# Tokeniser setup: a coefficient sum moved from the Vector engine to GpSimd, with its step names and waits; and a new power-of-two scale for the fp16 weight split

A Trainium2 kernel in raw Bass, reviewed for correctness before it was run.

## The reference

~~~python
import numpy as np
import jax
import jax.numpy as jnp
def _softmax(x, axis=-1):
    return jax.nn.softmax(x, axis=axis)
def _gelu(x):
    return jax.nn.gelu(x, approximate=True)
def _silu(x):
    return jax.nn.silu(x)
def _sigmoid(x):
    return jax.nn.sigmoid(x)
def _layernorm(x, axis=-1, eps=1e-05):
    m = jnp.mean(x, axis=axis, keepdims=True)
    v = jnp.var(x, axis=axis, keepdims=True)
    return (x - m) / jnp.sqrt(v + eps)
def _scatter_add(tgt, idx, src, axis=0):
    return tgt.at[idx].add(src)
def _segment_sum(src, seg, n):
    return jax.ops.segment_sum(src, seg, n)
kernel_name = 'mk_early_fusion_d1_tok_img2048_r4_1f2298'
def setup_inputs(seed: int=0):
    np.random.seed(seed)
    _w = jnp.asarray
    def _rec_inputs():
        import jax
        import jax.numpy as jnp
        _rk = jax.random.key(seed)
        x = -0.00178296 + 0.498989 * jax.random.normal(jax.random.fold_in(_rk, 1), (8, 256, 64, 2), jnp.float32)
        txt = 1.28965e-05 + 0.02 * jax.random.normal(jax.random.fold_in(_rk, 2), (8, 128, 512), jnp.float32)
        return (x, txt)
    x, txt = _rec_inputs()
    def _L0_tok_setup():
        import jax, jax.numpy as jnp
        import numpy as np
        H, N, CCH, LLEN = (256, 64, 1, 512)
        key = jax.random.key(seed)
        k1, k2 = jax.random.split(key, 2)
        log_dt = jax.random.uniform(k1, (H,), jnp.float32, float(np.log(0.001)), float(np.log(0.1)))
        C = 0.5 * jax.random.normal(k2, (CCH, H, N, 2), jnp.float32)
        log_w_real = jnp.full((H, N), float(np.log(0.5)), jnp.float32)
        w_imag = jnp.broadcast_to(np.pi * jnp.arange(N, dtype=jnp.float32), (H, N)) + jnp.zeros((H, N), jnp.float32)
        return {'C': C, 'log_dt': log_dt, 'log_w_real': log_w_real, 'w_imag': w_imag, 'L': LLEN}
    _L0_tok_all = _L0_tok_setup()
    _L0_tok_in = {k: v for k, v in _L0_tok_all.items() if k in ('log_dt', 'log_w_real', 'w_imag')}
    del _L0_tok_all
    def _L0_attn_setup():
        import jax, jax.numpy as jnp
        import numpy as np
        B, T, D_MODEL = (4, 1024, 512)
        D_LATENT = 128
        D_COMP = 64
        THETA = 10000.0
        LN_EPS = 1e-05
        def _rope_tables(seq_len: int, dim: int):
            inv_freq = 1.0 / THETA ** (jnp.arange(0, dim, 2, dtype=jnp.float32) / dim)
            freqs = jnp.arange(seq_len, dtype=jnp.float32)[:, None] * inv_freq[None, :]
            cos = jnp.concatenate([jnp.cos(freqs), jnp.cos(freqs)], axis=-1)
            sin = jnp.concatenate([jnp.sin(freqs), jnp.sin(freqs)], axis=-1)
            return (cos, sin)
        def _rotate_half(x):
            x1, x2 = jnp.split(x, 2, axis=-1)
            return jnp.concatenate([-x2, x1], axis=-1)
        key = jax.random.key(seed)
        ks = jax.random.split(key, 8)
        s = 0.02
        return {'x': jax.random.normal(ks[0], (B, T, D_MODEL), dtype=jnp.float32), 'W_to_kv': jax.random.normal(ks[1], (D_LATENT, D_MODEL), dtype=jnp.float32) * s, 'W_compress': jax.random.normal(ks[2], (D_COMP, D_LATENT), dtype=jnp.float32) * s, 'ln_gamma': jnp.ones((D_COMP,), dtype=jnp.float32), 'ln_beta': jnp.zeros((D_COMP,), dtype=jnp.float32), 'W_q_comp': jax.random.normal(ks[3], (D_COMP, D_COMP), dtype=jnp.float32) * s, 'W_kv_comp': jax.random.normal(ks[4], (2 * D_COMP, D_COMP), dtype=jnp.float32) * s, 'W_comp2lat': jax.random.normal(ks[5], (D_LATENT, D_COMP), dtype=jnp.float32) * s, 'W_out_res': jnp.zeros((D_MODEL, D_LATENT), dtype=jnp.float32), 'b_out_res': jnp.zeros((D_MODEL,), dtype=jnp.float32)}
    _L0_attn_all = _L0_attn_setup()
    _L0_attn_in = {k: v for k, v in _L0_attn_all.items() if k in ('W_to_kv', 'W_compress', 'ln_gamma', 'ln_beta', 'W_q_comp', 'W_kv_comp', 'W_comp2lat', 'W_out_res', 'b_out_res')}
    del _L0_attn_all
    def _L0_ffn_setup():
        import jax, jax.numpy as jnp
        import numpy as np
        N_EXPERTS = 8
        TOP_K = 2
        N_GROUP = 4
        TOPK_GROUP = 2
        ROUTED_SCALE = 1.0
        def _group_limited_topk(scores):
            T, N = scores.shape
            E = N // N_GROUP
            group_scores = scores.reshape(T, N_GROUP, E).max(axis=-1)
            _, gidx = jax.lax.top_k(group_scores, TOPK_GROUP)
            gmask = jax.nn.one_hot(gidx, N_GROUP, dtype=scores.dtype).sum(1)
            smask = jnp.repeat(gmask, E, axis=1)
            masked = jnp.where(smask > 0, scores, jnp.zeros((), scores.dtype))
            topk_w, topk_i = jax.lax.top_k(masked, TOP_K)
            return (topk_w, topk_i)
        key = jax.random.key(seed)
        ks = jax.random.split(key, 8)
        B, S, H, F, FS, N = (2, 256, 512, 352, 704, N_EXPERTS)
        std = jnp.float32(0.02)
        return {'hidden_states': jax.random.normal(ks[0], (B, S, H), jnp.float32), 'gate_weight': jax.random.normal(ks[1], (N, H), jnp.float32) * std, 'gate_w': jax.random.normal(ks[2], (N, F, H), jnp.float32) * std, 'up_w': jax.random.normal(ks[3], (N, F, H), jnp.float32) * std, 'down_w': jax.random.normal(ks[4], (N, H, F), jnp.float32) * std, 'sh_gate_w': jax.random.normal(ks[5], (FS, H), jnp.float32) * std, 'sh_up_w': jax.random.normal(ks[6], (FS, H), jnp.float32) * std, 'sh_down_w': jax.random.normal(ks[7], (H, FS), jnp.float32) * std}
    _L0_ffn_all = _L0_ffn_setup()
    _L0_ffn_in = {k: v for k, v in _L0_ffn_all.items() if k in ('gate_weight', 'gate_w', 'up_w', 'down_w', 'sh_gate_w', 'sh_up_w', 'sh_down_w')}
    del _L0_ffn_all
    return {'x': x, 'txt': txt, 'L0_tok_log_dt': _L0_tok_in['log_dt'], 'L0_tok_log_w_real': _L0_tok_in['log_w_real'], 'L0_tok_w_imag': _L0_tok_in['w_imag'], 'L0_attn_W_to_kv': _L0_attn_in['W_to_kv'], 'L0_attn_W_compress': _L0_attn_in['W_compress'], 'L0_attn_ln_gamma': _L0_attn_in['ln_gamma'], 'L0_attn_ln_beta': _L0_attn_in['ln_beta'], 'L0_attn_W_q_comp': _L0_attn_in['W_q_comp'], 'L0_attn_W_kv_comp': _L0_attn_in['W_kv_comp'], 'L0_attn_W_comp2lat': _L0_attn_in['W_comp2lat'], 'L0_attn_W_out_res': _L0_attn_in['W_out_res'], 'L0_attn_b_out_res': _L0_attn_in['b_out_res'], 'L0_ffn_gate_weight': _L0_ffn_in['gate_weight'], 'L0_ffn_gate_w': _L0_ffn_in['gate_w'], 'L0_ffn_up_w': _L0_ffn_in['up_w'], 'L0_ffn_down_w': _L0_ffn_in['down_w'], 'L0_ffn_sh_gate_w': _L0_ffn_in['sh_gate_w'], 'L0_ffn_sh_up_w': _L0_ffn_in['sh_up_w'], 'L0_ffn_sh_down_w': _L0_ffn_in['sh_down_w']}
def reference(x, txt, L0_tok_log_dt, L0_tok_log_w_real, L0_tok_w_imag, L0_attn_W_to_kv, L0_attn_W_compress, L0_attn_ln_gamma, L0_attn_ln_beta, L0_attn_W_q_comp, L0_attn_W_kv_comp, L0_attn_W_comp2lat, L0_attn_W_out_res, L0_attn_b_out_res, L0_ffn_gate_weight, L0_ffn_gate_w, L0_ffn_up_w, L0_ffn_down_w, L0_ffn_sh_gate_w, L0_ffn_sh_up_w, L0_ffn_sh_down_w):
    import jax
    import jax.numpy as jnp
    def _L0_tok_ref(C, log_dt, log_w_real, w_imag, L):
        import jax, jax.numpy as jnp
        import numpy as np
        H, N, CCH, LLEN = (256, 64, 1, 512)
        dt = jnp.exp(log_dt)
        Cc = C[..., 0] + 1j * C[..., 1]
        w = -jnp.exp(log_w_real) + 1j * w_imag
        dtA = w * dt[:, None]
        K = dtA[:, :, None] * jnp.arange(L)
        Cm = Cc * (jnp.exp(dtA) - 1.0) / w
        K = jnp.einsum('chn,hnl->chl', Cm, jnp.exp(K))
        return 2 * K.real
    def _L0_attn_ref(x, W_to_kv, W_compress, ln_gamma, ln_beta, W_q_comp, W_kv_comp, W_comp2lat, W_out_res, b_out_res):
        import jax, jax.numpy as jnp
        import numpy as np
        B, T, D_MODEL = (4, 1024, 512)
        D_LATENT = 128
        D_COMP = 64
        THETA = 10000.0
        LN_EPS = 1e-05
        def _rope_tables(seq_len: int, dim: int):
            inv_freq = 1.0 / THETA ** (jnp.arange(0, dim, 2, dtype=jnp.float32) / dim)
            freqs = jnp.arange(seq_len, dtype=jnp.float32)[:, None] * inv_freq[None, :]
            cos = jnp.concatenate([jnp.cos(freqs), jnp.cos(freqs)], axis=-1)
            sin = jnp.concatenate([jnp.sin(freqs), jnp.sin(freqs)], axis=-1)
            return (cos, sin)
        def _rotate_half(x):
            x1, x2 = jnp.split(x, 2, axis=-1)
            return jnp.concatenate([-x2, x1], axis=-1)
        Bx, Tx, _ = x.shape
        dc = W_compress.shape[0]
        kv_latent = x @ W_to_kv.T
        c = kv_latent @ W_compress.T
        mu = jnp.mean(c, axis=-1, keepdims=True)
        var = jnp.mean((c - mu) ** 2, axis=-1, keepdims=True)
        ch = (c - mu) * jax.lax.rsqrt(var + LN_EPS) * ln_gamma + ln_beta
        q = ch @ W_q_comp.T
        kv = ch @ W_kv_comp.T
        k, v = jnp.split(kv, 2, axis=-1)
        cos, sin = _rope_tables(Tx, dc)
        q = q * cos + _rotate_half(q) * sin
        k = k * cos + _rotate_half(k) * sin
        scale = 1.0 / jnp.sqrt(jnp.float32(dc))
        scores = jnp.einsum('btd,bsd->bts', q, k) * scale
        causal = jnp.tril(jnp.ones((Tx, Tx), dtype=bool))
        scores = jnp.where(causal[None], scores, jnp.float32(-1e+30))
        attn = jax.nn.softmax(scores, axis=-1)
        o = jnp.einsum('bts,bsd->btd', attn, v)
        z = o @ W_comp2lat.T
        out = z @ W_to_kv + z @ W_out_res.T + b_out_res
        return out
    def _L0_ffn_ref(hidden_states, gate_weight, gate_w, up_w, down_w, sh_gate_w, sh_up_w, sh_down_w):
        import jax, jax.numpy as jnp
        import numpy as np
        N_EXPERTS = 8
        TOP_K = 2
        N_GROUP = 4
        TOPK_GROUP = 2
        ROUTED_SCALE = 1.0
        def _group_limited_topk(scores):
            T, N = scores.shape
            E = N // N_GROUP
            group_scores = scores.reshape(T, N_GROUP, E).max(axis=-1)
            _, gidx = jax.lax.top_k(group_scores, TOPK_GROUP)
            gmask = jax.nn.one_hot(gidx, N_GROUP, dtype=scores.dtype).sum(1)
            smask = jnp.repeat(gmask, E, axis=1)
            masked = jnp.where(smask > 0, scores, jnp.zeros((), scores.dtype))
            topk_w, topk_i = jax.lax.top_k(masked, TOP_K)
            return (topk_w, topk_i)
        B, S, H = hidden_states.shape
        h = hidden_states.reshape(-1, H)
        logits = h.astype(jnp.float32) @ gate_weight.astype(jnp.float32).T
        scores = jax.nn.softmax(logits, axis=-1)
        topk_w, topk_i = _group_limited_topk(scores)
        topk_w = (topk_w * ROUTED_SCALE).astype(h.dtype)
        wmat = (jax.nn.one_hot(topk_i, N_EXPERTS, dtype=topk_w.dtype) * topk_w[..., None]).sum(axis=1)
        g = jnp.einsum('th,nfh->ntf', h, gate_w)
        u = jnp.einsum('th,nfh->ntf', h, up_w)
        e = jnp.einsum('ntf,nhf->nth', jax.nn.silu(g) * u, down_w)
        routed = jnp.einsum('nth,tn->th', e, wmat)
        sg = h @ sh_gate_w.T
        su = h @ sh_up_w.T
        shared = jax.nn.silu(sg) * su @ sh_down_w.T
        return (routed + shared).reshape(B, S, H)
    h = _L0_tok_ref(x, L0_tok_log_dt, L0_tok_log_w_real, L0_tok_w_imag, 512)
    h = jnp.concatenate([h, txt], axis=1)
    h = h + _L0_attn_ref(_layernorm(h, axis=-1), L0_attn_W_to_kv, L0_attn_W_compress, L0_attn_ln_gamma, L0_attn_ln_beta, L0_attn_W_q_comp, L0_attn_W_kv_comp, L0_attn_W_comp2lat, L0_attn_W_out_res, L0_attn_b_out_res)
    h = h + _L0_ffn_ref(_layernorm(h, axis=-1), L0_ffn_gate_weight, L0_ffn_gate_w, L0_ffn_up_w, L0_ffn_down_w, L0_ffn_sh_gate_w, L0_ffn_sh_up_w, L0_ffn_sh_down_w)
    return h
_drawn_inputs = setup_inputs
def setup_inputs(seed=0):
    import zlib
    import numpy as np
    out = dict(_drawn_inputs(seed))
    spreads = {'L0_tok_log_w_real': (-0.6931471824645996, 0.2),
     'L0_attn_ln_gamma': (1.0, 0.6),
     'L0_attn_ln_beta': (0.0, 0.1),
     'L0_attn_W_out_res': (0.0, 0.1),
     'L0_attn_b_out_res': (0.0, 0.1)}
    factors = {'L0_attn_W_q_comp': 8.0}
    for name, (base, spread) in spreads.items():
        noise = np.random.default_rng([zlib.crc32(name.encode()), seed]).standard_normal(out[name].shape)
        drawn = base * np.exp(spread * noise) if base else spread * noise
        out[name] = jnp.asarray(drawn.astype(out[name].dtype))
    for name, factor in factors.items():
        out[name] = (out[name] * factor).astype(out[name].dtype)
    return out
~~~

## The kernel before

This version passed the check below.

Parts that the change does not touch are left out, as marked.

~~~python
from contextlib import ExitStack
import concourse.bass as bass
import numpy as np
from concourse import mybir
F32 = mybir.dt.float32
I32 = mybir.dt.int32
U32 = mybir.dt.uint32
F16 = mybir.dt.float16
ALU = mybir.AluOpType
ACT = mybir.ActivationFunctionType
AX = mybir.AxisListType
P = 128
B, H, N, D = 8, 256, 64, 512
TXT = 128
S = H + TXT
TB = S // P
NT = B * TB
ROWS = B * S
DC = 64
E, EG = 8, 4
F = 352
KC = D // P
FCH = [(0, P), (P, P), (2 * P, F - 2 * P)]
BLK = 2 * KC * F + len(FCH) * D
NSH = 2
NB = NSH + E
SLOT_TILES = (2 * ROWS + E * (P - 1)) // P
HALF = N
PW, AW = 64, 8
HC = 32
NCHUNK = H // HC
LN_EPS = 1e-5
SCALE = DC**-0.5
MAGIC = 1.5 * 2.0**23
TWO_PI = 2 * np.pi
NEG = -1.0e30
WORK = 8640
X_SCALE = 2.0**11
W_SCALE = 2.0**10
TOP = 2.0**15
TINY = 2.0**-60
PIECES = 8
PIECE = BLK // PIECES
EARLY_BLOCKS = B // 2
class Steps:
    def __init__(self, sem, names, looped=False):
        self.sem, self.names, self.looped, self.done = sem, list(names), looped, 0
        assert len(set(self.names)) == len(self.names)
    def at(self, name, i=0):
        n = self.names.index(name) + 1
        if not self.looped:
            return n
        return (i + 1) * len(self.names) + n
    def last(self, i=0):
        return self.done if not self.looped else (i + 1) * len(self.names) + self.done
    def turn(self):
        self.done = 0
    def now(self, name):
        assert self.names[self.done % len(self.names)] == name, (name, self.names[self.done % len(self.names)])
        self.done += 1
        return self.sem
def columns(items):
    cols, at = {}, 0
    for name, width in items:
        cols[name] = (at, at + width)
        at += width
    return cols, at
EARLY, NEARLY = columns([
    ("iota_b", PW), ("iota_a", AW), ("iota_al", AW), ("phase", 1), ("phase_rad", 1), ("half_pi", 1),
    ("half_pi_low", 1), ("low", 1), ("high", 1),
])
ROPE, NROPE = columns([("cos", S), ("sin", S), ("mask", P)])
LATE, NLATE = columns([
    ("ident", P), ("before", P), ("ones", P), ("rank_g", EG), ("rank_e", E), ("one_e", E), ("slot_tile", SLOT_TILES), ("token", NT), ("scan", E * NT), ("minus_half", NT), ("w_scale", 1),
])
PAR, NPAR = columns([
    ("to_kv", D), ("compress_T", DC), ("out_res_T", D), ("lat_2", 2 * DC), ("q", P), ("q_rot", P), ("k", P),
    ("k_rot", P), ("v", P), ("gamma", 1), ("beta", 1), ("bias", D),
])
SIN_PI = 3.1415925
LIM = 0.5 - 2e-7
C1 = 6.28125
C2 = round((TWO_PI - C1) * 2**21) / 2**21
C3 = 2 * np.pi - C1 - C2
LN2_HIGH = 11357 / 16384
def fill(cols, n, values):
    t = np.zeros((P, n), np.float32)
    for name, value in values.items():
        a, b = cols[name]
        t[:, a:b] = value if np.ndim(value) == 0 else np.asarray(value, np.float64).reshape(-1, b - a)
    return t
def early_table():
    real = (np.arange(P) < HALF)[:, None]
# ... lines 94 to 109 left out
def late_table():
    p = np.arange(P)[:, None]
    return fill(LATE, NLATE, {
        "ident": np.eye(P), "before": p < np.arange(P)[None, :], "ones": 1.0,
        "rank_g": EG - np.arange(EG), "rank_e": E - np.arange(E), "one_e": 1.0,
        "slot_tile": np.arange(SLOT_TILES), "token": np.arange(NT)[None, :] * P + p,
        "scan": np.tile(np.arange(NT) > 0, E), "minus_half": -0.5, "w_scale": W_SCALE,
    })
def pad_table():
    pad = np.zeros((P, SLOT_TILES, 2), np.uint32)
    pad[:, :, 0] = ROWS + np.arange(P)[:, None]
    return pad.reshape(P, -1)
def build(nc, a):
    with ExitStack() as ctx:
        def sb(name, shape, dt=F32):
            return ctx.enter_context(nc.sbuf_tensor(name, shape, dt))
        def sem(name):
            return ctx.enter_context(nc.semaphore(name))
        def steps(name, names, looped=False):
            return Steps(sem(name), names, looped)
        big = sb("big", [P, NB * BLK])
        work = sb("work", [P, WORK])
        early = sb("early", [P, NEARLY])
        late = sb("late", [P, NLATE])
        gate_T = sb("gate_T", [P, KC * E])
        PS = ctx.enter_context(nc.psum_tensor("PS", [P, 8, 512], F32))
        def cut(tile, at, *dims):
            n = int(np.prod(dims))
            v = tile[:, at:at + n]
            if len(dims) == 1:
                return v
            names = "abcd"[:len(dims)]
            return v.rearrange(f"p ({' '.join(names)}) -> p {' '.join(names)}", **dict(zip(names, dims)))
        def ec(name):
            return early[:, EARLY[name][0]:EARLY[name][1]]
        def lc(name):
            return late[:, LATE[name][0]:LATE[name][1]]
        ident = lc("ident")
        HT0 = NB * BLK - NT * D
        htok = cut(big, HT0, NT, D)
        Q = H * AW
        Y = cut(big, 0, B * AW, P)
        U, V, ZR, ZI, KR = (cut(big, 4 * Q + k * Q, Q) for k in range(5))
        T = [cut(big, HT0 + k * Q, Q) for k in range(2)]
        G1 = [cut(big, HT0 + (2 + k) * Q, Q) for k in range(2)]
        G2 = [cut(big, HT0 + (4 + k) * Q, Q) for k in range(2)]
        SA = [cut(work, k * H, H) for k in range(16)]
        MAG = [cut(work, 16 * H + k * Q, Q) for k in range(2)]
        POW = [cut(big, 4 * Q + 5 * Q + NPAR + NROPE + k * Q, Q) for k in range(2)]
        assert 4 * Q + 5 * Q + NPAR + NROPE + 2 * Q <= HT0
        CR, CI, TZ, GR, GI, MZ = T[0], T[1], G1[0], G1[1], G2[0], G2[1]
        A1, A2, B1, B2 = (cut(big, k * Q, Q) for k in range(4))
        assert Q == HC * PW
        s_early, s_dt, s_w, s_c, s_late, s_txt = (sem(n) for n in ("s_early", "s_dt", "s_w", "s_c", "s_late", "s_txt"))
        set_v = steps("set_v", [
            "xk", "xk2", "xf", "xf2", "xnum", "xden", "xrec", "xe", "xbits", "x", "rho", "s", "k", "k2", "s1", "s2", "s3", "r", "r2", "kz", "kz2", "rz", "den", "rden", "em", "sh2",
            "emsh", "t2", "er", "t3", "ei", "im2", "p1", "p2", "p3", "Dr", "p4", "p5", "p6", "Di", "al0", "al1",
            "be0", "be1", "A1", "A2", "U", "kI", "gI", "cI", "kR", "gR", "cR", "ZR", "ZI"])
        set_a = steps("set_a", ["xt", "th", "sh", "ch", "mz", "sinI", "sinR"])
        set_g = steps("set_g", ["a2", "b2", "m2", "mz", "tz", "B1", "B2", "V"])
        tok_v = steps("tok_v", ["t0", "k0", "g0", "ang0", "k1", "g1", "ang1", "G1_0", "P0", "G1_1", "P1"], True)
        tok_a = steps("tok_a", ["exp0", "exp1", "sin0", "sin1"], True)
        tok_e = steps("tok_e", ["ev0a", "ev0b", "ev1a", "ev1b"], True)
        tok_g = steps("tok_g", ["rb0", "t1", "rb1", "G2_0", "G2_1"], True)
        tok_p = steps("tok_p", ["mm0a", "mm0b", "mm1a", "mm1b"], True)
        TURNS = NCHUNK // 2
        tr_p = steps("tr_p", [f"bank{k}" for k in range(2 * B)])
        tr_v = steps("tr_v", [f"bank{k}" for k in range(0, 2 * B, 2)])
        tr_a = steps("tr_a", [f"bank{k}" for k in range(1, 2 * B, 2)])
        DT, EW, WI, RHO, S_, R, KS, RZ, SH, CH, TH, X1, X2, X3, X4, X5 = SA
        AL, BE = SH, CH
        XX, XK, XF, XTH = (cut(work, k * H, 2 * H) for k in (0, 4, 6, 8))
        def tok_sync(sp):
            sp.dma_start(cut(work, 0, 2 * H), a["dt_w"]).then_inc(s_dt, 16)
            sp.dma_start(WI, a["w_imag"]).then_inc(s_w, 16)
            sp.dma_start(early[:], a["early"]).then_inc(s_early, 16)
            sp.dma_start(CR, a["c_real"]).then_inc(s_c, 16)
            sp.dma_start(CI, a["c_imag"]).then_inc(s_c, 16)
            sp.dma_start(late[:], a["late"]).then_inc(s_late, 16)
            attn_sync(sp)
            sp.wait_ge(tok_p.sem, tok_p.at("mm1b", TURNS - 1))
            sp.dma_start(htok[:, 2::3, :], a["txt"]).then_inc(s_txt, 16)
        def tok_scalar(act):
            act.wait_ge(set_v.sem, set_v.at("xf2"))
            act.activation(XTH, XF, ACT.Tanh, scale=0.5).then_inc(set_a.now("xt"), 1)
            act.wait_ge(set_v.sem, set_v.at("rho"))
            act.activation(TH, RHO, ACT.Tanh, scale=0.5).then_inc(set_a.now("th"), 1)
            act.wait_ge(set_v.sem, set_v.at("r2"))
            act.wait_ge(s_early, 16)
            act.activation(SH, R, ACT.Sin, scale=SIN_PI).then_inc(set_a.now("sh"), 1)
            act.activation(CH, R, ACT.Sin, scale=SIN_PI, bias=ec("half_pi_low")).then_inc(set_a.now("ch"), 1)
            act.wait_ge(set_g.sem, set_g.at("mz"))
            act.activation(MZ, MZ, ACT.Exp).then_inc(set_a.now("mz"), 1)
            act.wait_ge(set_v.sem, set_v.at("cI"))
            act.activation(GI, GI, ACT.Sin, scale=-TWO_PI).then_inc(set_a.now("sinI"), 1)
            act.wait_ge(set_v.sem, set_v.at("cR"))
            act.activation(GR, GR, ACT.Sin, scale=-TWO_PI, bias=ec("half_pi")).then_inc(set_a.now("sinR"), 1)
            act.sem_inc(tok_a.sem, len(tok_a.names))
            act.sem_inc(tok_e.sem, len(tok_e.names))
            def leave(i, u):
                for x in range(2):
                    act.wait_ge(tok_p.sem, tok_p.at(f"mm{u}{'ab'[x]}", i - 1))
                    act.activation(
                        Y[:, :, bass.ds(i * 32 + (u * 16 + x * 8 - 32), 8)],
                        PS[:, 2 * u + x, :].rearrange("p (h c) -> p c h", h=8), ACT.Copy,
                    ).then_inc(tok_e.now(f"ev{u}{'ab'[x]}"), 1)
            def turn(i):
                for u in range(2):
                    act.wait_ge(tok_g.sem, tok_g.at(f"rb{u}", i))
                    act.activation(MAG[u], MAG[u], ACT.Exp).then_inc(tok_a.now(f"exp{u}"), 1)
                if not isinstance(i, int):
                    leave(i, 0)
                for u in range(2):
                    act.wait_ge(tok_v.sem, tok_v.at(f"ang{u}", i))
                    act.activation(T[u], T[u], ACT.Sin, scale=-TWO_PI, bias=ec("phase_rad")).then_inc(tok_a.now(f"sin{u}"), 1)
                if not isinstance(i, int):
                    leave(i, 1)
            turn(0)
            with act.Fori(1, TURNS) as i:
                turn(i)
            leave(TURNS, 0)
            leave(TURNS, 1)
            for k in range(1, 2 * B, 2):
                act.wait_ge(tr_p.sem, tr_p.at(f"bank{k}"))
                act.activation(tr_out(k), tr_in(k), ACT.Copy).then_inc(tr_a.now(f"bank{k}"), 1)
        def tr_out(k):
            c, a0 = k // 2, (k % 2) * 4
            return htok[:, 3 * c:3 * c + 2, a0 * PW:(a0 + 4) * PW].rearrange("p t (a b) -> p t a b", b=PW)
        def tr_in(k):
            return PS[:, 4 + k % 4, :].rearrange("p (a t b) -> p t a b", a=4, t=2)
        def over_b(x):
            return x.unsqueeze(2).broadcast_to([P, HC, PW])
        def tok_gpsimd(pool):
            pool.wait_ge(set_v.sem, set_v.at("x"))
            pool.tensor_tensor(X4, EW, EW, ALU.mult).then_inc(set_g.now("a2"), 1)
            pool.wait_ge(s_w, 16)
            pool.tensor_tensor(X5, WI, WI, ALU.mult).then_inc(set_g.now("b2"), 1)
            pool.wait_ge(set_g.sem, set_g.at("b2"))
            pool.tensor_tensor(X4, X4, X5, ALU.add).then_inc(set_g.now("m2"), 1)
            pool.wait_ge(set_v.sem, set_v.at("rho"))
            pool.wait_ge(s_early, 16)
            pool.tensor_tensor(
                MZ.rearrange("p (h a) -> p h a", a=AW), RHO.unsqueeze(2).broadcast_to([P, H, AW]),
                ec("iota_a").unsqueeze(1).broadcast_to([P, H, AW]), ALU.mult).then_inc(set_g.now("mz"), 1)
            pool.wait_ge(set_v.sem, set_v.at("rz"))
            pool.tensor_tensor(
                TZ.rearrange("p (h a) -> p h a", a=AW), RZ.unsqueeze(2).broadcast_to([P, H, AW]),
                ec("iota_al").unsqueeze(1).broadcast_to([P, H, AW]), ALU.mult).then_inc(set_g.now("tz"), 1)
            pool.wait_ge(set_v.sem, set_v.at("be1"))
            pool.wait_ge(s_c, 32)
            pool.tensor_tensor(hc(B1), hc(CR), BE.unsqueeze(2).broadcast_to([P, H, B]), ALU.mult).then_inc(set_g.now("B1"), 1)
            pool.tensor_tensor(hc(B2), hc(CI), AL.unsqueeze(2).broadcast_to([P, H, B]), ALU.mult).then_inc(set_g.now("B2"), 1)
            pool.wait_ge(set_g.sem, set_g.at("B2"))
            pool.tensor_tensor(V, B1, B2, ALU.subtract).then_inc(set_g.now("V"), 1)
            pool.sem_inc(tok_g.sem, len(tok_g.names))
            pool.wait_ge(set_v.sem, set_v.at("ZI"))
            pool.wait_ge(set_g.sem, set_g.at("V"))
            with pool.Fori(0, TURNS) as i:
                for u in range(2):
                    if u == 1:
                        pool.wait_ge(tok_v.sem, tok_v.at("P1", i - 1))
                        pool.tensor_tensor(
                            T[1].rearrange("p (h b) -> p h b", b=PW), over_b(R[:, bass.ds(i * 64 + HC, HC)]),
                            ec("iota_b").unsqueeze(1).broadcast_to([P, HC, PW]), ALU.mult).then_inc(tok_g.now("t1"), 1)
                    pool.wait_ge(tok_v.sem, tok_v.at(f"P{u}", i - 1))
                    pool.tensor_tensor(
                        MAG[u].rearrange("p (h b) -> p h b", b=PW), over_b(RHO[:, bass.ds(i * 64 + u * 32, HC)]),
                        ec("iota_b").unsqueeze(1).broadcast_to([P, HC, PW]), ALU.mult).then_inc(tok_g.now(f"rb{u}"), 1)
                for u in range(2):
                    pool.wait_ge(tok_p.sem, tok_p.at(f"mm{u}b", i - 1))
                    pool.tensor_tensor(hca(G2[u]), chunk_c(V, i, u), chunk_a(ZI, i, u), ALU.mult).then_inc(
                        tok_g.now(f"G2_{u}"), 1)
        def hc(x):
            return x.rearrange("p (h c) -> p h c", c=B)
        def hca(x):
            return x.rearrange("p (h c a) -> p h c a", c=B, a=AW)
        def chunk_c(x, i, u):
            return hc(x)[:, bass.ds(i * 64 + u * 32, HC), :].unsqueeze(3).broadcast_to([P, HC, B, AW])
        def chunk_a(x, i, u):
            return x.rearrange("p (h a) -> p h a", a=AW)[:, bass.ds(i * 64 + u * 32, HC), :].unsqueeze(2).broadcast_to(
                [P, HC, B, AW])
        def tok_vector(dve):
            v = nc.vector
            def own():
                dve.wait_ge(set_v.sem, set_v.last())
            act_done = lambda name: dve.wait_ge(set_a.sem, set_a.at(name))
            dve.wait_ge(s_dt, 16)
            v.tensor_scalar(XK, XX, 1 / np.log(2), MAGIC, ALU.mult, ALU.add).then_inc(set_v.now("xk"), 1)
            own()
            v.tensor_scalar(XK, XK, MAGIC, -126.0, ALU.subtract, ALU.max).then_inc(set_v.now("xk2"), 1)
            own()
            v.scalar_tensor_tensor(XF, XK, -LN2_HIGH, XX, ALU.mult, ALU.add).then_inc(set_v.now("xf"), 1)
            own()
            v.scalar_tensor_tensor(XF, XK, -(np.log(2) - LN2_HIGH), XF, ALU.mult, ALU.add).then_inc(set_v.now("xf2"), 1)
            act_done("xt")
            own()
            v.tensor_scalar(XX, XTH, 1.0, None, ALU.add).then_inc(set_v.now("xnum"), 1)
            own()
            v.tensor_scalar(XF, XTH, -1.0, 1.0, ALU.mult, ALU.add).then_inc(set_v.now("xden"), 1)
            own()
            v.reciprocal(XF, XF).then_inc(set_v.now("xrec"), 1)
            own()
            v.tensor_tensor(XX, XX, XF, ALU.mult).then_inc(set_v.now("xe"), 1)
            own()
            v.tensor_scalar(XTH.bitcast(I32), XK, 127.0, 2.0**23, ALU.add, ALU.mult).then_inc(set_v.now("xbits"), 1)
            own()
            v.tensor_tensor(XX, XX, XTH, ALU.mult).then_inc(set_v.now("x"), 1)
            own()
            v.scalar_tensor_tensor(RHO, EW, -1.0, DT, ALU.mult, ALU.mult).then_inc(set_v.now("rho"), 1)
# ... lines 319 to 336 left out
            own()
            v.scalar_tensor_tensor(RZ, R, float(PW), KS, ALU.mult, ALU.subtract).then_inc(set_v.now("rz"), 1)
            act_done("th")
            own()
            v.tensor_scalar(X1, TH, -1.0, 1.0, ALU.mult, ALU.add).then_inc(set_v.now("den"), 1)
            own()
            v.reciprocal(X1, X1).then_inc(set_v.now("rden"), 1)
            own()
            v.scalar_tensor_tensor(TH, TH, 2.0, X1, ALU.mult, ALU.mult).then_inc(set_v.now("em"), 1)
            act_done("ch")
            own()
            v.scalar_tensor_tensor(X1, SH, 2.0, SH, ALU.mult, ALU.mult).then_inc(set_v.now("sh2"), 1)
            own()
            v.tensor_tensor(X2, TH, X1, ALU.mult).then_inc(set_v.now("emsh"), 1)
            own()
            v.tensor_tensor(X2, TH, X2, ALU.subtract).then_inc(set_v.now("t2"), 1)
            own()
            v.tensor_tensor(X2, X2, X1, ALU.subtract).then_inc(set_v.now("er"), 1)
            own()
            v.scalar_tensor_tensor(X3, SH, 2.0, CH, ALU.mult, ALU.mult).then_inc(set_v.now("t3"), 1)
            own()
            v.scalar_tensor_tensor(X3, TH, 1.0, X3, ALU.add, ALU.mult).then_inc(set_v.now("ei"), 1)
            dve.wait_ge(set_g.sem, set_g.at("m2"))
            own()
            v.reciprocal(X4, X4).then_inc(set_v.now("im2"), 1)
            own()
            v.tensor_tensor(X1, X3, WI, ALU.mult).then_inc(set_v.now("p1"), 1)
            own()
            v.tensor_tensor(X5, X2, EW, ALU.mult).then_inc(set_v.now("p2"), 1)
            own()
            v.tensor_tensor(X1, X1, X5, ALU.subtract).then_inc(set_v.now("p3"), 1)
            own()
            v.scalar_tensor_tensor(X1, X1, 2.0, X4, ALU.mult, ALU.mult).then_inc(set_v.now("Dr"), 1)
            own()
            v.tensor_tensor(X3, X3, EW, ALU.mult).then_inc(set_v.now("p4"), 1)
            own()
            v.tensor_tensor(X2, X2, WI, ALU.mult).then_inc(set_v.now("p5"), 1)
            own()
            v.tensor_tensor(X3, X3, X2, ALU.add).then_inc(set_v.now("p6"), 1)
            own()
            v.scalar_tensor_tensor(X2, X3, -2.0, X4, ALU.mult, ALU.mult).then_inc(set_v.now("Di"), 1)
            own()
            v.tensor_copy(AL[0:HALF], X1[0:HALF]).then_inc(set_v.now("al0"), 1)
            own()
            v.tensor_scalar(AL[HALF:P], X2[HALF:P], -1.0, None, ALU.mult).then_inc(set_v.now("al1"), 1)
            own()
            v.tensor_scalar(BE[0:HALF], X2[0:HALF], -1.0, None, ALU.mult).then_inc(set_v.now("be0"), 1)
            own()
            v.tensor_scalar(BE[HALF:P], X1[HALF:P], -1.0, None, ALU.mult).then_inc(set_v.now("be1"), 1)
            own()
            dve.wait_ge(s_c, 32)
            v.tensor_tensor(hc(A1), hc(CR), AL.unsqueeze(2).broadcast_to([P, H, B]), ALU.mult).then_inc(set_v.now("A1"), 1)
            own()
            v.tensor_tensor(hc(A2), hc(CI), BE.unsqueeze(2).broadcast_to([P, H, B]), ALU.mult).then_inc(set_v.now("A2"), 1)
            own()
            v.tensor_tensor(U, A1, A2, ALU.add).then_inc(set_v.now("U"), 1)
            dve.wait_ge(s_early, 16)
            own()
            dve.wait_ge(set_g.sem, set_g.at("tz"))
            for x, g, quarter in (("I", GI, 0.0), ("R", GR, 0.25)):
                v.tensor_scalar(KR, TZ, quarter, MAGIC, ALU.add, ALU.add).then_inc(set_v.now("k" + x), 1)
                own()
                v.scalar_tensor_tensor(g, KR, MAGIC, TZ, ALU.subtract, ALU.subtract).then_inc(set_v.now("g" + x), 1)
                own()
                v.tensor_scalar(g, g, quarter - LIM, quarter + LIM, ALU.max, ALU.min).then_inc(set_v.now("c" + x), 1)
            act_done("sinR")
            own()
            v.tensor_tensor(ZR, MZ, GR, ALU.mult).then_inc(set_v.now("ZR"), 1)
            own()
            v.tensor_tensor(ZI, MZ, GI, ALU.mult).then_inc(set_v.now("ZI"), 1)
            dve.sem_inc(tok_v.sem, len(tok_v.names))
            own()
            dve.wait_ge(set_g.sem, set_g.at("V"))
            with dve.Fori(0, TURNS) as i:
                for u in range(2):
                    if u == 0:
                        dve.wait_ge(tok_v.sem, tok_v.at("P0", i - 1))
                        v.tensor_tensor(
                            T[0].rearrange("p (h b) -> p h b", b=PW), over_b(R[:, bass.ds(i * 64, HC)]),
                            ec("iota_b").unsqueeze(1).broadcast_to([P, HC, PW]), ALU.mult).then_inc(tok_v.now("t0"), 1)
                        dve.wait_ge(tok_v.sem, tok_v.at("t0", i))
                    else:
                        dve.wait_ge(tok_g.sem, tok_g.at("t1", i))
                        dve.wait_ge(tok_v.sem, tok_v.at("g0", i))
                    v.tensor_scalar(KR, T[u], ec("phase"), MAGIC, ALU.add, ALU.add).then_inc(tok_v.now(f"k{u}"), 1)
                    dve.wait_ge(tok_v.sem, tok_v.at(f"k{u}", i))
                    v.scalar_tensor_tensor(T[u], KR, MAGIC, T[u], ALU.subtract, ALU.subtract).then_inc(
                        tok_v.now(f"g{u}"), 1)
                    dve.wait_ge(tok_v.sem, tok_v.at(f"g{u}", i))
                    v.tensor_scalar(T[u], T[u], ec("low"), ec("high"), ALU.max, ALU.min).then_inc(tok_v.now(f"ang{u}"), 1)
                for u in range(2):
                    dve.wait_ge(tok_p.sem, tok_p.at(f"mm{u}b", i - 1))
                    v.tensor_tensor(hca(G1[u]), chunk_c(U, i, u), chunk_a(ZR, i, u), ALU.mult).then_inc(
                        tok_v.now(f"G1_{u}"), 1)
                    dve.wait_ge(tok_a.sem, tok_a.at(f"sin{u}", i))
                    v.tensor_tensor(POW[u], MAG[u], T[u], ALU.mult).then_inc(tok_v.now(f"P{u}"), 1)
            dve.wait_ge(s_late, 16)
            for k in range(0, 2 * B, 2):
                dve.wait_ge(tr_p.sem, tr_p.at(f"bank{k}"))
                v.tensor_copy(tr_out(k), tr_in(k)).then_inc(tr_v.now(f"bank{k}"), 1)
        def tok_tensor(pe):
            pe.sem_inc(tok_p.sem, len(tok_p.names))
            with pe.Fori(0, TURNS) as i:
                for u in range(2):
                    pe.wait_ge(tok_v.sem, tok_v.at(f"P{u}", i))
                    pe.wait_ge(tok_g.sem, tok_g.at(f"G2_{u}", i))
                    for x in range(2):
                        pe.wait_ge(tok_e.sem, tok_e.at(f"ev{u}{'ab'[x]}", i - 1))
                        for hr in range(8):
                            for half in range(2):
                                h = half * 16 + x * 8 + hr
                                out = PS[HALF * half:HALF * (half + 1), 2 * u + x, hr * 64:(hr + 1) * 64]
                                lhsT = POW[u][:, h * PW:(h + 1) * PW]
                                pe.matmul(out, lhsT, G1[u][:, h * 64:(h + 1) * 64], start=True, stop=False)
                                mm = pe.matmul(out, lhsT, G2[u][:, h * 64:(h + 1) * 64], start=False, stop=True)
                        mm.then_inc(tok_p.now(f"mm{u}{'ab'[x]}"), 1)
            pe.wait_ge(s_late, 16)
            pe.wait_ge(tok_e.sem, tok_e.at("ev1b", TURNS - 1))
            for k in range(2 * B):
                if k >= 4:
                    t = tr_v if k % 2 == 0 else tr_a
                    pe.wait_ge(t.sem, t.at(f"bank{k - 4}"))
                for x in range(4):
                    mm = pe.transpose(PS[:, 4 + k % 4, x * P:(x + 1) * P], Y[:, 4 * k + x, :], ident)
                mm.then_inc(tr_p.now(f"bank{k}"), 1)
        AT0 = 4 * Q + 5 * Q
        at_next = [AT0]
# ... lines 464 to 469 left out
        WCC, WSUM, WO = alloc(KC, DC), alloc(D), alloc(D)
        XN = [alloc(D) for _ in range(2)]
        XNT = [alloc(D) for _ in range(2)]
        CN, CH_T, QR, KROT, TQ, TK, VS, OT = alloc(3, 2 * DC), alloc(S), alloc(S), alloc(S), alloc(S), alloc(S), alloc(3, P), alloc(S)
        PR = [alloc(6 * P) for _ in range(2)]
        PT = [alloc(6 * P) for _ in range(2)]
        CSQ = TQ.rearrange("p (a b) -> p a b", a=3)
# ... lines 477 to 481 left out
        ST, MEAN, RS = small(NT, 6), small(NT), small(NT)
        CSUM, CVAR, CRS = small(6), small(6), small(6)
        NMAX, NMS, SUM, RSUM = small(2, 3), small(2, 3), small(2, 3), small(2, 3)
# ... lines 485 to 488 left out
        P_AT = [0, P, 3 * P]
        T_AT = [0, 3 * P, 5 * P]
        W6 = range(6)
        PAIRS = B // 2
        s_par, s_rope = sem("s_par"), sem("s_rope")
        STAT_STEPS = ["m_sum", "m_mean", "m_dev", "m_dev2", "m_ve", "m_vo", "m_eps"]
        pre_p = steps("pre_p", ["wcc", "wo"])
        pre_v = steps("pre_v", ["wsum", "wcc", "wo"] + [f"st{k}" for k in range(6)] + STAT_STEPS)
        pre_g = steps("pre_g", ["rs", "rs_rest"])
        rest_v = steps("rest_v", [f"st{k}" for k in range(6, NT)] + STAT_STEPS)
        co_v = steps("co_v", [f"x{w}" for w in W6] + ["csum", "cn", "csq", "cvar", "ceps", "chn"], True)
        co_p = steps("co_p", ["T0", "T1"] + [x for w in range(4) for x in (f"C{w}", f"T{w + 2}")] + ["C4", "C5"], True)
        co_a = steps("co_a", [f"xT{w}" for w in W6], True)
        co_g = steps("co_g", [f"hb{w}" for w in W6] + ["crs"], True)
        OUT_STEPS = ["h0", "h1", "st0", "h2", "st1", "h3", "h4", "st2", "h5", "st3", "st4", "st5"]
        at_v = steps("at_v", ["q1", "q2", "q", "k1", "k2", "k"]
                     + [f"{x}{b}" for b in range(2) for x in ("mx0_", "mx1_", "mx2_", "nms")]
                     + [f"{x}{b}" for b in range(2) for x in ("rsum", "pn0_", "pn1_", "pn2_")]
                     + ["pt0", "pt1"] + OUT_STEPS, True)
        at_g = steps("at_g", [f"low{k}" for k in range(PIECES)], True)
        at_a = steps("at_a", ["chT", "vs", "high0", "scaled0", "high1", "scaled1"]
                     + [f"exp0_{t}" for t in range(3)] + ["high2", "scaled2"] + [f"exp1_{t}" for t in range(3)]
                     + ["high3", "scaled3", "pt0", "high4", "scaled4", "pt1", "high5", "scaled5", "oT"]
                     + [f"{x}{k}" for k in range(6, PIECES) for x in ("high", "scaled")], True)
        at_p = steps("at_p", ["ct", "q", "qr", "k", "kr", "v", "sc0", "sc1", "pt0a", "pt0b", "pt1a", "pt1b", "O0", "O1"]
                     + [f"out{w}" for w in W6], True)
        def attn_sync(sp):
# ... lines 516 to 822 left out
        def attn_scalar(act):
# ... lines 824 to 830 left out
            def split(i, k):
                act.wait_ge(s_stage[k % 2], (i * (PIECES // 2) + (k // 2 + 1)) * 16)
                act.activation(part_at(i, k, 0), STAGE[k % 2], ACT.Copy, scale=W_SCALE).then_inc(at_a.now(f"high{k}"), 1)
                act.wait_ge(at_a.sem, at_a.at(f"high{k}", i))
                act.activation(STAGE[k % 2], STAGE[k % 2], ACT.Copy, scale=W_SCALE).then_inc(at_a.now(f"scaled{k}"), 1)
            for w in W6:
                copy_x(0, w)
# ... lines 838 to 881 left out
        GS, GT, GSEL = small(NT, EG), small(NT, EG), small(NT, EG)
        M0, M1, TMAX = small(NT), small(NT), small(NT)
        TOT, INCL = small(E, NT), small(E, NT)
        NTILE, TINCL, BASE = small(E), small(E), small(E)
        SL, SLT, IDX = small(2, NT), small(2, NT), small(2 * NT).bitcast(U32)
        PAY = small(2 * NT, 2)
        ident16 = small(P // 2).bitcast(F16)
        STAGE0 = small(PIECE)
        EXPT, EOFF = small(SLOT_TILES), small(SLOT_TILES).bitcast(I32)
        SLOTS = small(SLOT_TILES, 2)
        G_NUM = [small(2).bitcast(U32) for _ in range(2)]
        S_NUM = [small(2).bitcast(U32) for _ in range(2)]
        x_at = st_at[0]
        X = [small(D) for _ in range(2)]
        XT = [small(D) for _ in range(2)]
        RX, XS, RXT = ([cut(big, AT0 + (k * 4 + u) * D, D) for u in range(4)] for k in range(3))
        XS, RXT = [x.bitcast(F16) for x in XS], [x.bitcast(F16) for x in RXT]
        GATE16 = small(KC * E).bitcast(F16)
        SG = [small(F) for _ in range(2)]
        AT = [small(3 * P).bitcast(F16) for _ in range(2)]
        AC = [small(3 * P).bitcast(F16) for _ in range(2)]
        AMX, ARC = small(2), small(2)
        YO = [small(D) for _ in range(2)]
        EXPC = cut(work, sc_at, SLOT_TILES, E)
        X16, XT16 = [x.bitcast(F16) for x in X], [x.bitcast(F16) for x in XT]
        STAGE = [STAGE0, cut(work, x_at, PIECE)]
# ... lines 908 to 914 left out
        LG_TURNS = NT // 4
# ... lines 916 to 925 left out
        def lg_follows(i, u, n):
            return not isinstance(i, int) or 4 * i + u + n < NT
        mom_v = [steps(f"mom_v{k}", STAT_STEPS) for k in range(2)]
        mom_g = steps("mom_g", ["rs0", "rs1"])
        MOM = (slice(0, NT - 6), slice(NT - 6, NT))
        ro_v = steps("ro_v", [
            "lmax", "lsub", "sum", "rsum", "score", "gs"]
            + [f"{x}{k}" for k in "gh" for x in ("max_", "eq_", "rk_", "mrk_", "sel_", "out_")] + ["gsel", "ms"]
            + [f"{x}{k}" for k in "01" for x in ("max_", "eq_", "rk_", "mrk_", "sel_", "out_")] + ["sel"]
            + ["tot", "before", "incl", "nt", "nt2", "nt3", "tincl", "base", "base2", "excl", "exclb", "slot"]
            + ["p0", "r0", "p1", "r1", "t", "t2", "t3", "i56", "idx", "tok0", "tok1", "w0", "w1", "cmp", "exp", "expc", "eoff"])
        ro_a = steps("ro_a", ["exp"])
        ro_p = steps("ro_p", ["count"])
        def router_sync(sp):
            sp.wait_ge(tr_p.sem, tr_p.at(f"bank{2 * B - 1}"))
# ... lines 941 to 1116 left out
        def router_scalar(act):
# ... lines 1118 to 1134 left out
            act.wait_ge(ro_v.sem, ro_v.at("lsub"))
            act.activation(SC, SC, ACT.Exp, scale=1 / (X_SCALE * W_SCALE)).then_inc(ro_a.now("exp"), 1)
        def router_tensor(pe):
            pe.wait_ge(at_v.sem, at_v.at("st5", PAIRS - 1))
# ... lines 1139 to 1214 left out
        XB, GB, UB, TBK, OB = 0, (1, 2), (3, 4), 5, (6, 7)
        big16 = big[:].bitcast(F16)
        def moe_tensor(pe, m, offset, x_sem, between=None):
# ... lines 1218 to 1222 left out
            def turn_x(i, t):
                pe.wait_ge(x_sem[t % 2], (i * (m.tt // 2) + (t // 2 + 1)) * 16)
                if m.from_(i, t, 1):
                    pe.wait_ge(m.xcopy, m.tile(i, t))
# ... lines 1227 to 1256 left out
            def slot(i, c):
                wo = offset(pe, i, c)
                if c % nb == 0:
                    pe.wait_ge(m.xcopy, m.tile(i, c // nb + 1))
# ... lines 1261 to 1275 left out
        def moe_scalar(act, m, split=None):
            nb = m.nb
            def copy_x(i, t):
                act.wait_ge(m.xturn, m.tile(i, t + 1))
# ... lines 1280 to 1287 left out
            def slot(i, c):
# ... lines 1289 to 1292 left out
                if m.from_(i, c, 2):
                    act.wait_ge(m.low, m.unit(i, c - 1))
                act.activation(SG[u], PS[:, GB[u], 0:F], ACT.Silu, scale=1 / (X_SCALE * W_SCALE)).then_inc(m.silu, 1)
                if m.from_(i, c, 1):
                    copy_a(i, c - 1)
# ... lines 1298 to 1308 left out
        def moe_vector(dve, m, result, split=None, between=None):
            v = nc.vector
            def slot(i, c):
# ... lines 1312 to 1317 left out
                dve.wait_ge(m.up, m.unit(i, c + 1))
                v.scalar_tensor_tensor(a, a, 1 / (X_SCALE * W_SCALE * W_SCALE), PS[:, UB[u], 0:F], ALU.mult, ALU.mult).then_inc(m.mul, 1)
                dve.wait_ge(m.mul, m.unit(i, c + 1))
                if m.from_(i, c, 2):
# ... lines 1322 to 1347 left out
        def split_scalar_high(act, i, c):
            act.wait_ge(s_late_stage, (shared.unit(i, c) + 1) * 16)
            act.activation(split_place(i, c, 0), STAGE0, ACT.Copy, scale=W_SCALE).then_inc(s_split_high, 1)
        def split_vector(dve, i, c):
            dve.wait_ge(s_split_high, shared.unit(i, c) + 1)
            nc.vector.scalar_tensor_tensor(split_place(i, c, 1), STAGE0, W_SCALE, split_place(i, c, 0), ALU.mult,
                                           ALU.subtract).then_inc(s_split_low, 1)
        def shared_offset(pe, i, c):
# ... lines 1356 to 1371 left out
        def routed_result(dve, i, t):
            u = t % 2
            if routed.from_(i, t, 2):
                dve.wait_ge(s_added, routed.tile(i, t))
# ... lines 1376 to 1385 left out
        def shared_sync(sp):
            def rows_of(x, i, t):
                return x[bass.ds(i * (shared.tt * P) + t * P, P), :]
            def load_x(i, t):
                if shared.from_(i, t, 2):
                    sp.wait_ge(shared.xturn, shared.tile(i, t - 1))
# ... lines 1392 to 1396 left out
            def store(i, t):
                sp.wait_ge(shared.y, (shared.tile(i, t) + 1) * NSH)
# ... lines 1399 to 1508 left out
def declare(nc, a):
    a["h2"] = nc.dram_tensor("h2_dram", (ROWS, D), F32, kind="Internal").ap()
    a["x2"] = nc.dram_tensor("x2_dram", (ROWS + P, 2 * D), F16, kind="Internal").ap()
    a["slots"] = nc.dram_tensor("slots_dram", (SLOT_TILES * P, 2), U32, kind="Internal").ap()
    a["out"] = nc.dram_tensor("out_dram", (ROWS + P, D), F32, kind="ExternalOutput").ap()
# ... lines 1514 to 1551 left out
def kernel(**inputs):
# ... lines 1553 to 1557 left out
    a = {k: nc.dram_tensor(f"in_{k}", v.shape, mybir.dt.from_np(v.dtype), kind="ExternalInput").ap() for k, v in given.items()}
# ... lines 1559 to 1563 left out
~~~

## The change

The sum `U = A1 + A2` leaves the Vector engine's long chain of setup steps and runs on GpSimd straight after `V`, so the Vector engine goes on to the `kI`/`gI`/`cI` steps sooner. The step `"U"` moves from `set_v` to `set_g`. GpSimd waits for `A2` before the add, and the Vector engine waits for `U` before its main loop. `W_SCALE` drops from 2^10 to 2^8, so the high and low fp16 halves of the expert and gate weights sit at a smaller magnitude, and every factor that undoes the scale follows the constant.

~~~diff
--- before.py
+++ after.py
@@ -35,9 +35,9 @@
 TWO_PI = 2 * np.pi
 NEG = -1.0e30
 WORK = 8640
 X_SCALE = 2.0**11
-W_SCALE = 2.0**10
+W_SCALE = 2.0**8
 TOP = 2.0**15
 TINY = 2.0**-60
 PIECES = 8
 PIECE = BLK // PIECES
@@ -163,11 +163,11 @@
         s_early, s_dt, s_w, s_c, s_late, s_txt = (sem(n) for n in ("s_early", "s_dt", "s_w", "s_c", "s_late", "s_txt"))
         set_v = steps("set_v", [
             "xk", "xk2", "xf", "xf2", "xnum", "xden", "xrec", "xe", "xbits", "x", "rho", "s", "k", "k2", "s1", "s2", "s3", "r", "r2", "kz", "kz2", "rz", "den", "rden", "em", "sh2",
             "emsh", "t2", "er", "t3", "ei", "im2", "p1", "p2", "p3", "Dr", "p4", "p5", "p6", "Di", "al0", "al1",
-            "be0", "be1", "A1", "A2", "U", "kI", "gI", "cI", "kR", "gR", "cR", "ZR", "ZI"])
+            "be0", "be1", "A1", "A2", "kI", "gI", "cI", "kR", "gR", "cR", "ZR", "ZI"])
         set_a = steps("set_a", ["xt", "th", "sh", "ch", "mz", "sinI", "sinR"])
-        set_g = steps("set_g", ["a2", "b2", "m2", "mz", "tz", "B1", "B2", "V"])
+        set_g = steps("set_g", ["a2", "b2", "m2", "mz", "tz", "B1", "B2", "V", "U"])
         tok_v = steps("tok_v", ["t0", "k0", "g0", "ang0", "k1", "g1", "ang1", "G1_0", "P0", "G1_1", "P1"], True)
         tok_a = steps("tok_a", ["exp0", "exp1", "sin0", "sin1"], True)
         tok_e = steps("tok_e", ["ev0a", "ev0b", "ev1a", "ev1b"], True)
         tok_g = steps("tok_g", ["rb0", "t1", "rb1", "G2_0", "G2_1"], True)
@@ -260,8 +260,10 @@
             pool.tensor_tensor(hc(B1), hc(CR), BE.unsqueeze(2).broadcast_to([P, H, B]), ALU.mult).then_inc(set_g.now("B1"), 1)
             pool.tensor_tensor(hc(B2), hc(CI), AL.unsqueeze(2).broadcast_to([P, H, B]), ALU.mult).then_inc(set_g.now("B2"), 1)
             pool.wait_ge(set_g.sem, set_g.at("B2"))
             pool.tensor_tensor(V, B1, B2, ALU.subtract).then_inc(set_g.now("V"), 1)
+            pool.wait_ge(set_v.sem, set_v.at("A2"))
+            pool.tensor_tensor(U, A1, A2, ALU.add).then_inc(set_g.now("U"), 1)
             pool.sem_inc(tok_g.sem, len(tok_g.names))
             pool.wait_ge(set_v.sem, set_v.at("ZI"))
             pool.wait_ge(set_g.sem, set_g.at("V"))
             with pool.Fori(0, TURNS) as i:
@@ -387,10 +389,8 @@
             dve.wait_ge(s_c, 32)
             v.tensor_tensor(hc(A1), hc(CR), AL.unsqueeze(2).broadcast_to([P, H, B]), ALU.mult).then_inc(set_v.now("A1"), 1)
             own()
             v.tensor_tensor(hc(A2), hc(CI), BE.unsqueeze(2).broadcast_to([P, H, B]), ALU.mult).then_inc(set_v.now("A2"), 1)
-            own()
-            v.tensor_tensor(U, A1, A2, ALU.add).then_inc(set_v.now("U"), 1)
             dve.wait_ge(s_early, 16)
             own()
             dve.wait_ge(set_g.sem, set_g.at("tz"))
             for x, g, quarter in (("I", GI, 0.0), ("R", GR, 0.25)):
@@ -405,9 +405,9 @@
             own()
             v.tensor_tensor(ZI, MZ, GI, ALU.mult).then_inc(set_v.now("ZI"), 1)
             dve.sem_inc(tok_v.sem, len(tok_v.names))
             own()
-            dve.wait_ge(set_g.sem, set_g.at("V"))
+            dve.wait_ge(set_g.sem, set_g.at("U"))
             with dve.Fori(0, TURNS) as i:
                 for u in range(2):
                     if u == 0:
                         dve.wait_ge(tok_v.sem, tok_v.at("P0", i - 1))
~~~

## The check

The check is the build for the chip, then a run in the instruction-level simulator with its race detector on. The run must end, and the outputs must be finite and agree with the reference within bounds. The ways it can end:

A. it passes
B. a data race: two accesses to the same memory (SBUF, PSUM or DRAM) that nothing orders, a PSUM bank conflict among them
C. a semaphore race: a wait that different increments can meet, or an increment or clear that is not ordered with a wait and can change what the wait sees
D. deadlock or hang: instructions wait on each other for ever, whether the build finds the cycle, the simulator stops, or the run times out
E. NaN or inf turns up in an output or on the way
F. wrong values: finite, but they differ from the reference by more than the check allows
G. a read of memory that was never written or still holds another tile's data, or an access out of bounds
H. the build refuses the kernel: no space, an operand or instruction that the hardware rules do not allow, or a check of the builder such as low-precision accumulation
I. the chip stops the program with an error

## The review, before the run

**Inputs of the moved add.** `A1` and `A2` are written by the Vector engine and now read by GpSimd. The order comes from `pool.wait_ge(set_v.sem, set_v.at("A2"))`. An `own()` stands between the two products, so the `A2` count also implies that `A1` has finished. Later `set_v` steps only raise the count, and none can stand in for `A2`.

**Readers of `U`.** Only `chunk_c(U, i, u)` in the Vector loop reads it. The gate before the loop is now `dve.wait_ge(set_g.sem, set_g.at("U"))`, which is 9. GpSimd makes exactly nine increments: a2, b2, m2, mz, tz, B1, B2, V, U. The value 9 cannot be reached until all have completed.

**`V` and its wait.** GpSimd still waits for `at("V")`, 8, before the loop reads `V`, now with `U` issued in between. `U` could meet that wait only by finishing before `V` on the same in-order engine. The passing version already relies on this order: the Vector engine waits for `m2` while `mz` may be in flight, and PE waits for `G2_0` with `G2_1` behind it.

**Reuse of memory.**
- `A1..B2` occupy `big[0:4Q]`, which is 8192 words, and `Y` covers the same words. ACT writes `Y` only after `tok_p`. PE needs `P0` from the Vector loop, which follows the `U` wait, and `G2_0` from GpSimd, which follows the `V` wait. Both adds have therefore finished reading.
- `T[0]` is `CR`. The Vector write `t0` follows the wait for 9, so `B1` is done with it. `T[1]` is `CI`. GpSimd's `t1` follows its `ZI` wait, so `A2` is done, and its earlier `B2` wait covers its own read.
- `U` is at 4Q, and `KR`, written by `kI`, is at 8Q. They are disjoint, so the `kI` steps may overlap the add.
- `G1` and `G2` reuse `TZ`, `GR`, `GI` and `MZ`. The `own()` after `ZI` and GpSimd's `ZI` wait still cover those.

**Removed `own()`.** A second `own()` remains before the `kI` step and waits for `A2`.

**Step lists.** After `A2` the next `set_v.now` is `"kI"`, which matches the shortened list. `"V"` then `"U"` matches `set_g`. The shown waits on these two lists look values up by name or, in `own()`, take the running count from `last()`. A left-out wait on `set_v.at("U")` would break the build, but none appears in the visible code.

**Deadlock.** GpSimd waits for `A2`, which needs `m2`, ACT results and `s_c`, all earlier than the add. The Vector engine waits for `U` only after issuing `ZI`. The `tok_g.sem_inc` priming now follows the add, and it depends on nothing in the loop. There is no cycle.

**Hardware rules.** The add is fp32 from SBUF to SBUF. GpSimd already does an fp32 `ALU.add` for `m2`.

**Weight scale.** The visible uses all follow the constant: the high copy, the in-place scaled copy, `split_vector`, the `w_scale` column, Silu and Exp with `1 / (X_SCALE * W_SCALE)`, and the product factor `1 / (X_SCALE * W_SCALE * W_SCALE)`. That last factor removes the up projection's scale and leaves 1/W_SCALE to cancel the down projection's.

A weight of 0.02 becomes about 5 instead of 20, so overflow is further away. In 4..8 the fp16 step is 2^-8, so the low half is at most 2^-9 and keeps a step of about 2^-20. About 1/32 of low halves fall under 2^-14 and are subnormal, with a step of 2^-24, against about 1/128 before. Even if all those were flushed, the error would be about 1e-5 of a weight on 3% of weights. That is far below output significance and leaves only a remote chance of changing a near-tied expert choice. With subnormals kept, precision is essentially unchanged.

**Least trust.** The scale deserves the least trust, because the left-out result and gate lines could hold a literal 2^10. The named constant and the `w_scale` column make that unlikely.

A 0.91, B 0.02, C 0.01, D 0.01, E 0.005, F 0.03, G 0.005, H 0.008, I 0.002

Forecast: A

## The result

The version passed the check.

## Which parts matter

Each of these was run through the same check:

- the change without its part at lines 264 to 264 (from `pool.sem_inc(tok_g.sem, len(tok_g.names))`) of the kernel before: deadlocked ("DeadlockException: Deadlock detected! / simulate(): machine quiescent with 7 timeline(s) still parked — deadlock: /   core 0 I-2296: parked on SemWait { wait: SyncWait { sync_type: semaphore, id: 108, ant_name: Some("set_g"), wait_mode: sem_ge_imm, wait_value: Some(9), wait_reg: None }, receive_overhead_ns: 11 }")
- the change without its part at lines 391 to 392 (from `own()`) of the kernel before: was refused by the build ("AssertionError: ('U', 'kI') /   line 1487, in build: @block.vector /   line 1489, in _: tok_vector(dve)")
- the change without its part at lines 409 to 409 (from `dve.wait_ge(set_g.sem, set_g.at("V"))`) of the kernel before: passed the check

## Why

**Order into the sum.** `A1` and `A2` are written by the Vector engine, with `own()` between them, and read by GpSimd behind `pool.wait_ge(set_v.sem, set_v.at("A2"))`. In the new list `"A2"` is step 46 and `"kI"` is step 47. The `own()` that remains before the `kI` step waits for 46, so a count of 46 means both products are done. Waiting on `"A1"`, 45, would have let the add read `A2` while it was being written (not run).

**Counts of set_g.** GpSimd now makes nine increments, and `at("U")` is 9. In code order, GpSimd's `set_g` increments all stand before its loop, and the Vector engine's wait stands after `ZI` and before its own loop. With GpSimd's wait and add left out, the increments stop at 8. The simulator then stopped on a wait for `set_g` with `wait_value: Some(9)`: the Vector engine waits for a ninth increment that no GpSimd instruction makes. The message names only this one of seven parked timelines.

**Step names.** `now` asserts the order of the names. With the old sum still in the Vector program, the build stopped at `AssertionError: ('U', 'kI')`. Removing the name from `set_v` and removing the instruction have to go together.

**Order from the sum to its readers.** `U` is read by the `G1` products in the Vector loop. The changed gate, `dve.wait_ge(set_g.sem, set_g.at("U"))`, orders them, but it is not the only line that does. With the old wait on `"V"` the check still passed.

The code offers a second path. Before the first `G1` product, trip 0 waits with `dve.wait_ge(tok_g.sem, tok_g.at("t1", i))`. That value is 7: five from the priming, then `rb0`, then `t1`. GpSimd issues `t1` after the add, so on an in-order engine its completion stands behind `U`. The new wait says this directly and does not depend on where `t1` runs.

**Memory.** With `Q` = 2048, the inputs `A1` and `A2` lie in words 0 to 4095 of `big`, `U` in 8192 to 10239 and `KR` from 16384. `ZR` and `ZI` start at 12288 and 14336. The Vector steps that may now overlap the add do not touch its words. `Y` covers the inputs, but it is written only after PE. PE needs `P0`, which comes after the `t1` wait, so the add has read them by then.

**Scale.** The visible factors follow the constant. `1 / (X_SCALE * W_SCALE)` undoes the gate scale. `1 / (X_SCALE * W_SCALE * W_SCALE)` removes the up scale and leaves one factor for the down weights. A weight of 0.02 becomes about 5, far inside fp16 range. A literal 2^10 in place of any one `W_SCALE` in these factors would have left what it scales off by a factor of four (not run).

**Not settled.** No run isolates the scale. The pass covers it as a whole, including the left-out gate and result lines. How much error margin it costs is not shown.

## On a chip

The pass does not show how the chip's engines treat the fp16 low halves that fall into the subnormal range at the smaller scale; nothing shown settles that. The Trainium skill's page "GPSIMD Engine Reference" warns that consecutive GpSimd instructions are no barrier between its eight cores. By the code, the moved add reads Vector results behind a semaphore wait and works partition by partition, so it does not enter that case.

## The review in hindsight

The forecast, A, was right. The deciding step was tracing both directions of the move: "The order comes from `pool.wait_ge(set_v.sem, set_v.at("A2"))`" for the inputs, and the count of nine `set_g` increments against a wait for 9 for the result. The deadlock run confirms that count, and the build refusal confirms the point about the step lists.

Two small gaps remain. The review treats the wait on `"U"` as the order for the readers and does not notice that the `t1` wait in trip 0 already stands between the add and the first `G1` product. The run with the old wait on `"V"` passed, so the new wait was not needed for this check.

The estimate that about 3% of low halves are subnormal holds only for weights scaled into 4..8. Smaller weights have a larger share. Even if they were flushed, the absolute error of a weight would stay below 2^-14 / 256, about 2.4e-7, so the conclusion stands.

## What to carry to other kernels

When an instruction moves to another engine, check at least these together: a wait for its inputs on the new engine, its increment on the new semaphore, the removed name in the old step list, the wait of every reader, and the order before whatever next overwrites its inputs or its output. Here a missing increment deadlocked and a leftover step stopped the build. A reader's wait may be redundant because a later instruction of the same producer is already waited for, so a run that passes without it does not show that the reader needs no order. When a shared scale changes, find every factor that undoes it and compare the smallest halves with the fp16 range.
